# A change to a kernel

A Trainium2 kernel in raw Bass. Each change is traced through the code before it is run; then its result is given, and at the end why.

## The inputs

From the reference program:

~~~python
kernel_name = 'mk_macaron_d2_jaxref_r8_c91a48'
~~~

The reference program's inputs, by name, type and shape:

~~~text
L0_attn_x: float32 [2, 1024, 256]
L0_attn_w_qkv: float32 [6144, 256]
L0_attn_w_out: float32 [256, 2048]
L0_ffn_w_gate_up: float32 [2048, 256]
L0_ffn_w_proj: float32 [256, 1024]
L1_attn_W_Q: float32 [256, 256]
L1_attn_W_K: float32 [256, 256]
L1_attn_W_V: float32 [256, 256]
L1_ffn_gate_w: float32 [8, 256]
L1_ffn_gate_b: float32 [8]
L1_ffn_W1: float32 [8, 128, 256]
L1_ffn_W2: float32 [8, 256, 128]
L1_ffn_W3: float32 [8, 128, 256]
L1_ffn_Ws1: float32 [128, 256]
L1_ffn_Ws2: float32 [256, 128]
L1_ffn_Ws3: float32 [128, 256]
~~~

## The kernel

This version passes the check below. Parts that the changes do not touch are left out, as marked.

~~~python
import math
from collections import namedtuple
import numpy as np
import concourse.bass as bass
from concourse import mybir
from concourse.alu_op_type import AluOpType as ALU
B, S, D = 2, 1024, 256
P = 128
TT = S // P
DC = D // P
HALF = 512
NHALF = S // HALF
TPH = HALF // P
HEADS, HD = 16, 128
PAIRS = HEADS // 2
# ... lines 16 to 18 left out
NE, EI = 8, 128
NX = NE + 1
# ... lines 21 to 26 left out
GAMMA, SCALE_BASE = 0.96875, 64
# ... lines 28 to 40 left out
    scale = (vec[None, :] ** (t / f(SCALE_BASE))[:, None]).astype(f)
# ... lines 42 to 45 left out
    xpos = np.stack([x.T for x in (cos * scale, sin * scale, cos * down, sin * down)], 1).astype(f).copy()
    diff = np.arange(S)[None, :] - np.arange(P)[:, None]
    decay = np.where(diff >= 0, GAMMA ** np.maximum(diff, 0).astype(np.float64), 0.0).astype(f)
# ... lines 49 to 61 left out
        self.sem, self.stages, self.per_pair, self.per_head, self.first = sem, stages, per_pair, per_head, first
# ... lines 63 to 69 left out
    def before(self, b, stage):
        return sum(B * count for count, _ in self.stages[:stage]) + b * self.stages[stage][0]
    def in_pair(self, p, i):
        return self.first + p * self.per_pair + i
    def in_head(self, n, i):
        return n * self.per_head + i
def build_program(nc, x, w_qkv, w_out, w_gu, w_proj, W_Q, W_K, W_V, gate_w, gate_b, W1, W2, W3, Ws1, Ws2, Ws3,
                  t_rope, t_xpos, t_decay, t_small, t_ident, t_ones, t_tiles, t_ranks, out):
    f32, f32r, bf16, fp16 = mybir.dt.float32, mybir.dt.float32r, mybir.dt.bfloat16, mybir.dt.float16
    i32 = mybir.dt.int32
    ACT = mybir.ActivationFunctionType
    AX = mybir.AxisListType.X
    base = -(-nc.sbuf_base // 32) * 32
    place = {"at": base}
    size_of = {f32: 4, f32r: 4, i32: 4, bf16: 2, fp16: 2}
    def sb(name, shape, dt):
        n = size_of[dt]
        for s in shape[1:]:
            n *= s
        t = nc.alloc_sbuf_tensor_at(name, list(shape), dt, offset=place["at"])
        place["at"] += -(-n // 32) * 32
        return t
    SQ_PIECES = 16
    N_WEIGHTS, GATE, O_SHIFT = 5, 4, 24
    SIGN_BITS = -(1 << 31) + (1 << 15)
    ident = sb("ident", [P, P], f32)
    small = sb("small", [P, 32], f32)
    X = sb("X", [P, B, TT, D], f32)
# ... lines 98 to 121 left out
    o_back = sb("o_back", [P, 1], f32)
# ... lines 123 to 131 stand in the diff
    l_inv = sb("l_inv", [P, 3], f32)
    l_back = sb("l_back", [P, 3], f32)
    h_back = sb("h_back", [P, 1], f32)
    mo_back05 = sb("mo_back05", [P, 1], f32)
# ... lines 136 to 149 stand in the diff
    place["at"] = phase0
# ... lines 151 to 166 left out
        for part, groups, at in (("gu", NG_GU, of_gu), ("p", NG_P, of_p)):
# ... lines 168 to 192 left out
    w16_all = sb("w16", [P, NX * E_COLS], fp16)
    w16 = w16_all[:].rearrange("p (e h a d) -> p e h a d", e=NX, h=2, a=3)
    xpos = sb("xpos", [P, 4, S], f32)
    decay = sb("decay", [P, S], f32)
# ... lines 197 to 205 stand in the diff
    off = sb("off", [P, NE], f32)
    chosen = sb("chosen", [P, TT, NE], fp16)
# ... lines 208 to 211 left out
    rtab = sb("rtab", [P, 96], f32)
    top_scratch = place["at"]
    place["at"] = ones_at
    rank_w = sb("rank_w", [P, 2, P], fp16)
# ... lines 216 to 241 left out
        for i, (at, n) in enumerate(ats):
# ... lines 243 to 249 left out
    bo_h = sb("bo_h", [P, 2, HALF], f32)
# ... lines 251 to 256 left out
    MT = 4
    bT_hi = sb("bT_hi", [P, MT, HALF], fp16)
    bT_lo = sb("bT_lo", [P, MT, HALF], fp16)
# ... lines 260 to 312 left out
    X_STAGES = [(TT, TT), (HEADS * TT, 2 * TT), (TT, TT), (NX * TT, NX * TT), (TT, TT), (NX * TT, NX * TT)]
# ... lines 314 to 319 left out
    UNITS = SHARED[SORTED] + SHARED[DENSE] + ROUTED[:3] + TILES + ROUTED[3:]
    NUB = len(UNITS)
# ... lines 322 to 326 left out
    COMBINE_AT = {**{17 + t: (t,) for t in range(TT - 2)}, 15 + TT: (TT - 2, TT - 1)}
# ... lines 328 to 334 stand in the diff
    LOGITS, RANKS = slice(D, D + TT * NE), slice(D + TT * NE, D + (2 * TT + 1) * NE)
# ... lines 336 to 339 left out
    def added_by(n):
        return x_added.before(0, 5) + 4 * sum(u[0] != "x" for u in UNITS[:n + 1])
# ... lines 342 to 349 stand in the diff
    def xt_set(g):
# ... lines 351 to 384 left out
    SLOTS = 2 * TT
# ... lines 386 to 457 left out
    NP = B * PAIRS
    def block_done(s, body):
        done = {11: (0, 0), 15: (1, 0), 3: (2, -1), 7: (3, -1)}.get(s)
# ... lines 461 to 466 stand in the diff
        return body != "tail"
# ... lines 468 to 471 left out
    with ctx:
        def signal(name, per_b=0, per_pair=0, stages=1, per_head=0, first=0):
            parts = [(per_b // stages, per_b // stages)] * stages if isinstance(per_b, int) else per_b
            return Signal(ctx.enter_context(nc.semaphore(name)), parts, per_pair, per_head, first)
        two_banks = [ctx.enter_context(nc.psum_tensor(f"banks{i}", [P, 2 * HALF], f32)) for i in range(4)]
        bank = [two_banks[i // 2][:, (i % 2) * HALF:(i % 2 + 1) * HALF] for i in range(8)]
        consts_in = signal("consts_in")
# ... lines 479 to 488 left out
        x_added = signal("x_added", X_STAGES, SLOTS, first=B * TT)
# ... lines 490 to 503 left out
        mo_whi, mo_wlo, mo_wT_in = signal("mo_whi"), signal("mo_wlo"), signal("mo_wT_in")
        mo_logits, router_step, router_exp = (signal(n, 2 * c, stages=2) for n, c in (("mo_logits", 1), ("router_step", 20), ("router_exp", 1)))
        rows_hi, rows_lo, rank_psum, zeroed = (signal(n) for n in ("rows_hi", "rows_lo", "rank_psum", "zeroed"))
# ... lines 507 to 517 stand in the diff
            signal(n, 4) for n in ("r_even_ready", "r_odd_ready", "r_sine_odd", "r_cosine_odd", "r_sine_even", "r_cosine_even", "r_even", "r_odd"))
# ... lines 519 to 569 left out
# ... lines 570 to 576 stand in the diff
        assert sorted(DOWNS) == sorted(UPS)
# ... lines 578 to 587 left out
        def _(sp):
# ... lines 589 to 593 left out
# ... lines 594 to 600 stand in the diff
# ... lines 601 to 614 left out
            def load_for_norm(k):
# ... lines 616 to 620 left out
                for m, w in enumerate((W_Q, W_K, W_V)):
                    sp.dma_start(moe_raw[:, k % 2, m, :], w[(k - NX) * P:(k - NX + 1) * P]).then_inc(moe_in[k % 2].sem, 16)
            def load_expert(q):
                if q >= 2:
                    sp.wait_ge(mo_wlo.sem, 2 * (q - 1))
# ... lines 626 to 631 stand in the diff
# ... lines 632 to 637 left out
            sp.dma_start(xs.rearrange("(j p) c -> p j c", p=P), zeros[:].unsqueeze(1).broadcast_to([P, SLOT_TILES, 2 * D])).then_inc(xs_zero.sem, 16)
# ... lines 639 to 658 left out
            for p in range(NP):
                n = p // B
                turns = TURNS.get(body_of(p), {})
                for z in range(SLOTS):
# ... lines 663 to 676 left out
                    if z == TURN_OUT.get(body_of(p)):
# ... lines 678 to 713 stand in the diff
# ... lines 714 to 723 left out
        def _(pool):
# ... lines 725 to 730 left out
            def ffn(f, l):
                def lo(s):
                    pool.wait_ge(h_hi_done.sem, h_hi_done.in_head(f, s + 1))
                    at = (slice(None), s // FT % NHALF, s % FT, slice(None))
                    nc.gpsimd.tensor_tensor(hT_lo[at], ff_h[:, s % 3, :], fl(hT_hi[at]), ALU.subtract).then_inc(h_lo_pool.sem, 1)
# ... lines 736 to 751 left out
                for s in range(NS):
# ... lines 753 to 758 left out
                    if (f, phase, ht) == (0, 3, 5):
                        pool.wait_ge(w_norm_made.sem, 1)
                        nc.gpsimd.tensor_tensor(w_root[:], w_norm[:], neg_half[:, 0:N_WEIGHTS], ALU.pow).then_inc(w_root_made.sem, 1)
                    if ht in POOL_LO[f][phase]:
                        lo(s)
                    if ht:
                        sum_squares(s)
                    if phase and ht == SQUARES_AFTER:
# ... lines 767 to 775 stand in the diff
# ... lines 776 to 786 left out
            def attention_pair(body, base):
# ... lines 788 to 806 left out
                for s in range(SLOTS if has_slots(body) else 3):
# ... lines 808 to 823 left out
                    if has_slots(body):
                        if s == 1 and body == "first":
# ... lines 826 to 831 stand in the diff
# ... lines 832 to 903 left out
            def expert_lo(i):
                n = width(i)
                pool.wait_ge(mo_hi_done.sem, mo_hi_done.in_head(1, i + 1))
                nc.gpsimd.tensor_tensor(bT_lo[:, i % MT, 0:n], bo_h[:, i % 2, 0:n], bT_hi[:, i % MT, 0:n], ALU.subtract).then_inc(lo_pool.sem, 1)
            def last_experts(l):
# ... lines 909 to 912 left out
# ... lines 913 to 919 stand in the diff
# ... lines 920 to 930 left out
        def _(act):
# ... lines 932 to 935 left out
            def bf16_of(i):
                nc.scalar.activation(of_part(q_w, i), of_part(raw, i), copy).then_inc(w_bf16[i].sem, 1)
            def scaled(i):
                act.wait_ge(quant_step[i].sem, 2)
                to, scale = of_part(q_scaled, i), of_part(q_scale, i)
                nc.scalar.activation(to, scale.unsqueeze(2).broadcast_to([P, scale.shape[1], GROUP]), copy).then_inc(w_scaled[i].sem, 1)
            doubled_abs(0)
            doubled_abs(1)
# ... lines 944 to 950 stand in the diff
                act.wait_ge(xT_psum.sem, xT_psum.at(b, l * LN_GROUPS + half * DC + c + 1))
                nc.scalar.activation(x16[:, b, c, half, 0, :], src, copy).then_inc(xT_hi_done.sem, 1)
# ... lines 953 to 956 left out
            nc.scalar.activation(gwT[:].rearrange("p c e -> p (c e)"), bank[0][:, 0:DC * NE], copy).then_inc(setup_copied.sem, 1)
# ... lines 958 to 984 left out
            def ffn(f, l):
# ... lines 986 to 996 left out
                for s in range(NS):
# ... lines 998 to 1012 left out
                    if f == 0 and (phase, ht) in SQ_AT:
                        weights_squared(SQ_FIRST + SQ_AT.index((phase, ht)))
                    if phase in (1, 2) and ht == 6:
# ... lines 1016 to 1030 stand in the diff
                nc.scalar.activation(aT[:, m, :, 0, :], src.rearrange("p (c o) -> p c o", c=DC), copy,
                                     scale=w_inv[:, m:m + 1]).then_inc(w_hi_done.sem, 1)
# ... lines 1033 to 1059 left out
            def attention_pair(body, base):
# ... lines 1061 to 1087 left out
                def norm_squares(k):
                    act.wait_ge(moe_in[k % 2].sem, 48 * (k // 2 + 1))
                    raw = moe_raw[:, k % 2]
                    if k < NX:
                        nc.scalar.activation(raw[:, 0:2, :], raw[:, 0:2, :], ACT.Square, accum_out=l_sq[:, 0, k:k + 1]).then_inc(l_squared.sem, 1)
                        nc.scalar.activation(raw[:, 2, :], raw[:, 2, :], ACT.Square, accum_out=l_sq[:, 1, k:k + 1]).then_inc(l_squared.sem, 1)
                    else:
                        nc.scalar.activation(raw, raw, ACT.Square, accum_out=l_sq_r[:, k - NX:k - NX + 1]).then_inc(l_squared.sem, 1)
# ... lines 1096 to 1111 left out
                for s in range(SLOTS if has_slots(body) else TAIL):
# ... lines 1113 to 1123 left out
                    if split_at(body, base, s):
                        split_hi(*split_at(body, base, s))
                    if has_slots(body):
# ... lines 1127 to 1134 stand in the diff
                def pre(sig, i):
                    return sig.in_pair(0, i)
                nc.scalar.activation(rinv[:, 0:1], ident[:, 0:1], ACT.Exp)
# ... lines 1138 to 1152 left out
                attention_pair("last", NP - 1)
                attention_pair("tail", NP)
            def expert_weights_hi(q):
                if q == 0:
# ... lines 1157 to 1166 stand in the diff
                    act.wait_ge(mo_gate.sem, mo_gate.in_head(m, i + 1))
                    if i >= 2:
                        act.wait_ge(mo_h_ready.sem, mo_h_ready.in_head(m, i - 1))
                    nc.scalar.activation(mo_s[:, i % 2, :], bank[2 * (i % 2)], ACT.Silu, scale=l_back[:, 0:1]).then_inc(mo_silu.sem, 1)
                def hi(i):
                    e, c = UPS[i]
                    act.wait_ge(mo_h_ready.sem, mo_h_ready.in_head(m, i + 1))
                    nc.scalar.activation(mT_hi[:, (q0 + e) % LAG, c, :], mo_h[:, i % 2, :], copy).then_inc(mo_hi_done.sem, 1)
# ... lines 1175 to 1177 left out
                for i in range(NU):
# ... lines 1179 to 1189 left out
                    if i == 10:
# ... lines 1191 to 1198 stand in the diff
                    ln_hi(0, l + 1, 1)
            def retention_weights_hi(part):
                act.wait_ge(ret_in.sem, 16 * 3)
                if part == 2:
                    nc.scalar.activation(r_hi[:, part], r_raw[:, part], copy, scale=l_inv[:, 2:3]).then_inc(r_hi_done.sem, 1)
                    return
                raw = r_raw[:, part].rearrange("p c (i two) -> p c i two", two=2)
                for odd in range(2):
                    nc.scalar.activation(r_hi[:, part, :, odd * P:(odd + 1) * P], raw[:, :, :, odd], copy,
                                         scale=l_inv[:, 2:3]).then_inc(r_hi_done.sem, 1)
# ... lines 1209 to 1326 left out
        def _(dve):
# ... lines 1328 to 1432 left out
            def gate_weights_split():
                nc.vector.tensor_scalar(gwT_hi[:], gwT[:], w_inv[:, GATE:GATE + 1], None, ALU.mult).then_inc(gw_split.sem, 1)
                dve.wait_ge(gw_split.sem, 1)
                nc.vector.scalar_tensor_tensor(gwT_lo[:], gwT[:], w_inv[:, GATE:GATE + 1], gwT_hi[:], ALU.mult, ALU.subtract).then_inc(gw_split.sem, 1)
            def late_norm_sums():
                dve.wait_ge(l_squared.sem, N_SQUARES)
# ... lines 1439 to 1472 stand in the diff
                dve.wait_ge(silu_done.sem, silu_done.in_head(f, s + 1))
# ... lines 1474 to 1480 left out
            def ffn(f, l):
                def lo(s):
                    dve.wait_ge(h_hi_done.sem, h_hi_done.in_head(f, s + 1))
                    at = (slice(None), s // FT % NHALF, s % FT, slice(None))
                    nc.vector.tensor_tensor(hT_lo[at], ff_h[:, s % 3, :], fl(hT_hi[at]), ALU.subtract).then_inc(h_lo_done.sem, 1)
# ... lines 1486 to 1489 left out
                def add(phase, j):
# ... lines 1491 to 1495 left out
                    nc.vector.scalar_tensor_tensor(X[:, b, t, :], src[:, 0:D], inv05[:, t:t + 1], X[:, b, t, :],
                                                   ALU.mult, ALU.add).then_inc(x_added.sem, 1)
                    ln_statistics(b, l + 1, t)
                for s in range(NS):
                    phase, ht = s // FT, s % FT
                    if (f, s) == (0, 6):
                        down_weights(0)
# ... lines 1503 to 1510 stand in the diff
                        ln_lo(0, l, 1)
# ... lines 1512 to 1538 left out
                    if phase == 3:
                        if ht == 1:
# ... lines 1541 to 1548 stand in the diff
# ... lines 1549 to 1555 left out
                    if phase in (1, 2) and ht == 1:
# ... lines 1557 to 1569 stand in the diff
# ... lines 1570 to 1572 left out
                if f == 0:
                    for i in range(3):
# ... lines 1575 to 1582 stand in the diff
                    if f == 0 and j == 1:
                        ln_normalise(1, l + 1, 0)
            def weights_lo(m, src, ready):
                dve.wait_ge(w_hi_done.sem, ready)
                nc.vector.scalar_tensor_tensor(aT[:, m, :, 1, :], src.rearrange("p (c o) -> p c o", c=DC), w_inv[:, m:m + 1],
                                               aT[:, m, :, 0, :], ALU.mult, ALU.subtract).then_inc(w_lo_done.sem, 1)
# ... lines 1589 to 1609 left out
            def attention_pair(body, base):
# ... lines 1611 to 1649 left out
                for s in range(SLOTS if has_slots(body) else TAIL):
# ... lines 1651 to 1666 left out
                    for side in SIDES[body][s - 1] if s else SIDES[body_of(base - 1)][SLOTS - 1] if has_before(body) else []:
                        if body == "first" and s in AHEAD and side == AHEAD[s]:
                            continue
# ... lines 1670 to 1675 stand in the diff
# ... lines 1676 to 1683 left out
# ... lines 1684 to 1689 stand in the diff
# ... lines 1690 to 1693 left out
            def attention():
                def pre(sig, i):
                    return sig.in_pair(0, i)
                def rope_lo(j):
                    k = PRE_QKO[j]
                    part = (slice(None), 0, k // 2, slice(k % 2 * HALF, (k % 2 + 1) * HALF))
# ... lines 1700 to 1778 left out
            def experts(m, l):
# ... lines 1780 to 1801 left out
                for i in range(NU):
# ... lines 1803 to 1824 left out
                    if m == 0 and LN_AFTER < i <= LN_AFTER + 4:
                        k = i - LN_AFTER - 1
# ... lines 1827 to 1834 stand in the diff
# ... lines 1835 to 1894 left out
            def choice_weights(b):
# ... lines 1896 to 1899 left out
                done(nc.vector.tensor_reduce(wk[:, 0], weighted1, AX, ALU.add))
                done(nc.vector.tensor_reduce(wk[:, 1], weighted2, AX, ALU.add))
            def positions(b):
# ... lines 1903 to 1909 stand in the diff
                                             bounds.unsqueeze(1).broadcast_to([P, NE, NE]), ALU.is_gt))
                done(nc.vector.tensor_reduce(nt[:], over, AX, ALU.add))
                done(nc.vector.tensor_tensor(below, nt[:].unsqueeze(1).broadcast_to([P, NE, NE]), lower, ALU.mult))
                done(nc.vector.tensor_reduce(off[:], below, AX, ALU.add))
# ... lines 1914 to 1941 left out
            def last_experts(l):
                def product(i):
                    n = width(i)
                    dve.wait_ge(mo_up.sem, mo_up.in_head(1, i + 1))
                    dve.wait_ge(mo_silu.sem, mo_silu.in_head(1, i + 1))
                    if i >= 2:
# ... lines 1948 to 1960 stand in the diff
                        return
                    for i in range(2):
                        dve.wait_ge(mo_down.sem, mo_down.in_head(1, 2 * n + i + 1))
                        for j in range(2):
                            t = half * TPH + 2 * i + j
                            weight = dw[:, t, e:e + 1] if kind == "d" else mo_back05[:]
                            nc.vector.scalar_tensor_tensor(X[:, b, t, :], bank[half_bank(2 * n + i)][:, j * D:(j + 1) * D], weight,
                                                           X[:, b, t, :], ALU.mult, ALU.add).then_inc(x_added.sem, 1)
                for i in range(NUB):
# ... lines 1970 to 1977 left out
# ... lines 1978 to 1985 stand in the diff
# ... lines 1986 to 1988 left out
                    if i == 2:
                        for c in range(DC):
# ... lines 1991 to 1997 stand in the diff
                if part == 2:
                    dve.wait_ge(r_hi_done.sem, N_RET_SPLIT)
                    nc.vector.scalar_tensor_tensor(r_lo[:, part].rearrange("p c o -> p (c o)"), r_raw[:, part].rearrange("p c o -> p (c o)"),
                                                   l_inv[:, 2:3], r_hi[:, part].rearrange("p c o -> p (c o)"), ALU.mult,
                                                   ALU.subtract).then_inc(r_lo_done.sem, 1)
# ... lines 2003 to 2119 left out
        def _(pe):
# ... lines 2121 to 2125 left out
            def transpose_part(b, l, half, c, to):
                for j in range(TPH):
# ... lines 2128 to 2130 left out
                    last = nc.tensor.transpose(to[:, j * P:(j + 1) * P], XN[:, t, c * P:(c + 1) * P], ident[:])
                last.then_inc(xT_psum.sem, 1)
# ... lines 2133 to 2139 stand in the diff
            def transposed_sum(to, groups, i):
# ... lines 2141 to 2182 left out
            def ffn(f, l):
# ... lines 2184 to 2222 left out
                for s in range(NS):
# ... lines 2224 to 2229 left out
                    if s == (4 if f else 3):
                        if f:
# ... lines 2232 to 2251 stand in the diff
                        squares(phase - 1)
# ... lines 2253 to 2376 left out
            def attention():
# ... lines 2378 to 2401 left out
                attention_pair("tail", NP)
            def experts(m, l):
                q0, x0 = m * NX, x_added.before(0, l)
# ... lines 2405 to 2412 stand in the diff
                        pe.wait_ge(mo_h_ready.sem, mo_h_ready.in_head(m, i - 1))
# ... lines 2414 to 2470 left out
            def last_logits(b):
# ... lines 2472 to 2475 left out
                for t in range(TT):
                    half, rows = t // TPH, slice(t % TPH * P, (t % TPH + 1) * P)
                    for k in range(DC):
                        last = split3(bank[7][:, LOGITS][:, t * NE:(t + 1) * NE], x16[:, b, k, half, 0, rows], x16[:, b, k, half, 1, rows],
# ... lines 2480 to 2486 stand in the diff
                nc.tensor.matmul(to[:, 0:NE], earlier, of[:, 0:NE], start=True, stop=True)
# ... lines 2488 to 2692 left out
~~~

## The check

Each version is built for the chip and then run in the instruction-level simulator with its race detector on. The run must end, and the outputs must be finite and agree with the reference within bounds. A version can fail by a data race, a semaphore race, a deadlock, NaN or inf, wrong values, a read of memory that it has not written, or a refusal by the build. The simulator fills memory that was never written with NaN and refuses most reads of bytes that still belong to an earlier tile.

## Change 1, to the kernel above

~~~diff
--- before.py
+++ after.py
@@ -123,9 +123,7 @@
     l_sq = sb("l_sq", [P, 2, NX], f32)
     l_sq_r = sb("l_sq_r", [P, DC], f32)
     l_sum = sb("l_sum", [P, 3], f32)
-    l_max = sb("l_max", [3, 1], f32)
-    l_diag = sb("l_diag", [3, 3], f32)
-    l_ones = sb("l_ones", [3, P], f32)
+    l_max = sb("l_max", [P, 3], f32)
     l_norm = sb("l_norm", [P, 3], f32)
     l_root = sb("l_root", [P, 3], f32)
     l_pow = sb("l_pow", [P, 3], f32)
@@ -136,14 +134,22 @@
     rs_back = sb("rs_back", [P, 1], f32)
     moe_raw_at = place["at"]
     moe_raw = sb("moe_raw", [P, 2, 3, D], f32)
+    xn_at = place["at"]
     XN = sb("XN", [P, TT, D], f32)
     phase0 = place["at"]
+    place["at"] = xn_at
+    m16 = sb("m16", [P, 2, 2, 3, D], fp16)
+    l_all = sb("l_all", [P, P, 3], f32)
+    assert place["at"] <= phase0
+    w_rows = nc.dram_tensor("w_rows", (NX, 2, P, 3 * D), fp16, kind="Internal").ap()
+    l_rows = nc.dram_tensor("l_rows", (P, 3), f32, kind="Internal").ap()
     LAG = 4
     W_RANGE = 1024.0
     L_RANGE = 256.0
     N_NORM_LOADS = NX + DC
     N_SQUARES = 2 * NX + DC
-    N_L_SCALES = 11
+    N_L_SCALES = 10
+    N_CONSTS = 16 * 5
     ones = small[:, 0:1]
     rank = small[:, 1:1 + NE]
     neg_half = small[:, 16:16 + TT]
@@ -197,9 +203,7 @@
     r_hi = sb("r_hi", [P, 3, DC, D], fp16)
     r_lo = sb("r_lo", [P, 3, DC, D], fp16)
     scratch_at = place["at"]
-    m16 = sb("m16", [P, 2, 3, D], fp16)
     top_moe = place["at"]
-    place["at"] = scratch_at
     RO = sb("RO", [P, 8, TT, NE], f32)
     RS = [sb(f"RS{i}", [P, TT], f32) for i in range(7)]
     nt = sb("nt", [P, NE], f32)
@@ -328,7 +332,6 @@
     SCATTER_BEHIND = {0: (2,), 1: (3, 4), 2: (5, 6), 3: (7,)}
     GATHER_BEHIND = {15: (0, 1), 16: (2, 3), **{13 + t: (t,) for t in range(4, TT)}}
     TURN_BANK = [(7, 6), (7, 5)]
-    LO_BY_POOL = tuple(range(NUB))
     PICK_AFTER = 4
     ROWS_LO_AT, BEST_AFTER, SECOND_AFTER, POSITIONS_AFTER = (2, 11), 3, 8, 11
     XT_SETS = [(0,), (1, 2), (3, 4, 5)]
@@ -342,8 +345,7 @@
     def routed(b, step):
         return 2 * (N_BEST + N_WEIGHT) + b * (N_BEST + N_SECOND + N_POSITIONS + N_CHOICE) + step
     def lo_of_unit(i):
-        pooled = sum(k <= i for k in LO_BY_POOL)
-        return (lo_pool.sem, pooled) if i in LO_BY_POOL else (lo_vector.sem, i + 1 - pooled)
+        return lo_pool.sem, i + 1
     def width(i):
         kind, _, g, _ = UNITS[i]
         return GROUP_TILES[g] * P if kind == "x" else HALF
@@ -461,6 +463,18 @@
         return done if done and (body != "first" or done[1] == 0) and (body != "tail" or done[1] < 0) else None
     def pv_part(s):
         return (s - PV_LAG, 0) if s >= PV_LAG else (s - PV_LAG + SLOTS, -1)
+    NORM_PAIRS, NORM_SLOTS, SCALE_PAIR = (2, 7), (7, 9), 8
+    EXPERT_PAIRS, EXPERT_SLOTS = (9, 13), (9, 13)
+    def squares_at(p, s):
+        if NORM_PAIRS[0] <= p <= NORM_PAIRS[1] and s in NORM_SLOTS:
+            k = 2 * (p - NORM_PAIRS[0]) + NORM_SLOTS.index(s)
+            return k if k < N_NORM_LOADS else None
+        return None
+    def expert_at(p, s):
+        if EXPERT_PAIRS[0] <= p <= EXPERT_PAIRS[1] and s in EXPERT_SLOTS:
+            q = 2 * (p - EXPERT_PAIRS[0]) + EXPERT_SLOTS.index(s)
+            return q if q < NX else None
+        return None
     def body_of(p):
         return {0: "first", 1: "second", NP - 1: "last", NP: "tail"}.get(p, "odd" if p % B else "even")
     def has_slots(body):
@@ -507,11 +521,12 @@
         xs_zero, xs_in = signal("xs_zero"), signal("xs_in")
         xt_in = [signal(f"xt_in{i}") for i in range(len(XT_SETS))]
         y_copied, y_in, yg_in = signal("y_copied"), [signal(f"y_in{i}") for i in range(2)], [signal(f"yg_in{t}") for t in range(TT // 2)]
-        x_combined, lo_vector, lo_pool = signal("x_combined"), signal("lo_vector"), signal("lo_pool")
+        x_combined, lo_pool = signal("x_combined"), signal("lo_pool")
         mo_gate, mo_up, mo_silu, mo_h_ready, mo_hi_done, mo_lo_done = (
             signal(n, per_head=QUARTERS * NX) for n in ("mo_gate", "mo_up", "mo_silu", "mo_h_ready", "mo_hi_done", "mo_lo_done"))
         mo_down = signal("mo_down", per_head=2 * QUARTERS * NX)
-        l_squared, l_step, l_psum, l_rooted = (signal(n) for n in ("l_squared", "l_step", "l_psum", "l_rooted"))
+        l_squared, l_step, l_moved, l_rooted = (signal(n) for n in ("l_squared", "l_step", "l_moved", "l_rooted"))
+        w_rows_in = signal("w_rows_in")
         ret_in, tables_in = signal("ret_in"), signal("tables_in")
         r_hi_done, r_lo_done = signal("r_hi_done"), signal("r_lo_done")
         r_even_ready, r_odd_ready, r_sine_odd, r_cosine_odd, r_sine_even, r_cosine_even, r_even, r_odd = (
@@ -570,7 +585,6 @@
         LATE_DOWNS = [downs_after[i][1] for i in TWO_DOWNS]
         down_bank = [6 if n in LATE_DOWNS else 2 if n == NU - 1 else 4 for n in range(NU)]
         down_before = [max([k for k in range(n) if down_bank[k] == down_bank[n]], default=None) for n in range(NU)]
-        WEIGHTS_AFTER = {0: 2, 4: 3, 7: 4, 9: 5, 13: 6, 16: 7, 18: 8}
         LAST_OF_FIRST = down_no[NX - 1, 1]
         LN_AFTER = next(i for i in range(NU) if LAST_OF_FIRST in downs_after[i])
         assert LN_AFTER + 4 < NU
@@ -594,7 +608,6 @@
             sp.dma_start(ident[:], t_ident).then_inc(consts_in.sem, 16)
             sp.dma_start(small[:], t_small).then_inc(consts_in.sem, 16)
             sp.dma_start(ones_all[:], t_ones).then_inc(consts_in.sem, 16)
-            sp.dma_start(l_ones[:], t_ones[0:3]).then_inc(consts_in.sem, 16)
             sp.dma_start(X[:, 0], x[0].rearrange("(t p) d -> p t d", p=P)).then_inc(x_in[0].sem, 16)
             sp.dma_start(gw_raw[:], gate_w).then_inc(consts_in.sem, 16)
             sp.dma_start(gb[:], gate_b.rearrange("(a e) -> a e", a=1).broadcast_to([P, NE])).then_inc(consts_in.sem, 16)
@@ -626,6 +639,9 @@
                 else:
                     sp.wait_ge(l_squared.sem, 2 * NX + q + 1)
                 load_into(N_NORM_LOADS + q, q)
+            def store_expert(q):
+                sp.wait_ge(mo_wlo.sem, 2 * (q + 1))
+                sp.dma_start(w_rows[q].rearrange("h p c -> p h c"), m16[:, q % 2].rearrange("p h a d -> p h (a d)")).then_inc(w_rows_in.sem, 16)
             load_for_norm(0)
             load_for_norm(1)
             w_all_v = w_qkv.rearrange("(m n p) d -> m p n d", m=3, p=P)
@@ -678,36 +694,39 @@
                         turn_wo(n)
                     if p % B == 0 and z == 13 and n + 1 < PAIRS:
                         load_wo(n + 1)
-                    if p % B == 1 and p > 1 and z == 13:
-                        for k in (p - 1, p):
+                    if NORM_PAIRS[0] <= p < NORM_PAIRS[1] and z == 13:
+                        for k in (2 * (p - 1), 2 * (p - 1) + 1):
                             if k < N_NORM_LOADS:
                                 load_for_norm(k)
-                    if p == NP - 3 and z == 14:
+                    if p == NORM_PAIRS[1] and z == 15:
+                        sp.wait_ge(l_step.sem, 2)
+                        sp.dma_start(l_rows, l_sum[:]).then_inc(l_moved.sem, 16)
+                    if p == SCALE_PAIR and z == 1:
+                        sp.wait_ge(l_moved.sem, 16)
+                        sp.dma_start(l_all[:].rearrange("p r k -> p (r k)"), l_rows.rearrange("(a r) k -> a (r k)", a=1).broadcast_to([P, 3 * P])).then_inc(l_moved.sem, 16)
+                    if p == SCALE_PAIR and z == 13:
                         for q in (0, 1):
                             load_expert(q)
-            def turn_expert(e):
-                sp.wait_ge(mo_wlo.sem, 2 * (e + 1))
+                    if z in (EXPERT_SLOTS[0] + 3, EXPERT_SLOTS[1] + 2):
+                        q = expert_at(p, EXPERT_SLOTS[z != EXPERT_SLOTS[0] + 3])
+                        if q is not None:
+                            store_expert(q)
+                            if q + 2 < NX:
+                                load_expert(q + 2)
+            sp.wait_ge(x_added.sem, x_added.before(0, 2))
+            sp.wait_ge(w_rows_in.sem, 16 * NX)
+            for e in range(NX):
                 for part in range(2):
                     sp.dma_start_transpose(out=w16[:, e, part].rearrange("p a (c i) -> p (a c) i", c=DC),
-                                           in_=m16[:, part].rearrange("p a d -> p (a d)")).then_inc(mo_wT_in.sem, 16)
-            for e in range(2):
-                turn_expert(e)
-                load_expert(e + 2)
+                                           in_=w_rows[e, part]).then_inc(mo_wT_in.sem, 16)
+            for i in range(4):
+                sp.dma_start(xpos[:, i], t_xpos[:, i]).then_inc(tables_in.sem, 16)
+            sp.dma_start(decay[:], t_decay).then_inc(tables_in.sem, 16)
+            sp.dma_start(rtab[:], t_tiles).then_inc(consts_in.sem, 16)
+            sp.dma_start(rank_w[:], t_ranks).then_inc(consts_in.sem, 16)
             sp.wait_ge(x_added.sem, x_added.before(0, 3))
             for m, w in enumerate((W_Q, W_K, W_V)):
                 sp.dma_start(r_raw[:, m], w.rearrange("(c p) o -> p c o", p=P)).then_inc(ret_in.sem, 16)
-            for q in range(4, NX):
-                turn_expert(q - 2)
-                load_expert(q)
-                if q < 8:
-                    sp.dma_start(xpos[:, q - 4], t_xpos[:, q - 4]).then_inc(tables_in.sem, 16)
-                if q == 8:
-                    sp.dma_start(decay[:], t_decay).then_inc(tables_in.sem, 16)
-            for e in (NX - 2, NX - 1):
-                turn_expert(e)
-            sp.wait_ge(mo_wT_in.sem, 32 * NX)
-            sp.dma_start(rtab[:], t_tiles).then_inc(consts_in.sem, 16)
-            sp.dma_start(rank_w[:], t_ranks).then_inc(consts_in.sem, 16)
             sp.wait_ge(r_s_ready.sem, r_s_ready.at(1, len(RET_STEPS)))
             sp.wait_ge(xs_in.sem, 16 * TOPK * TT)
             for g in range(XG):
@@ -767,9 +786,6 @@
                         rsqrt_rms(phase - 1)
                     if phase == 2 and ht == 4:
                         rsqrt_ln(0, l + 1, 0)
-                    if (f, phase, ht) == (1, 1, 4):
-                        pool.wait_ge(l_step.sem, 5)
-                        nc.gpsimd.tensor_tensor(l_root[:], l_norm[:], neg_half[:, 0:3], ALU.pow).then_inc(l_rooted.sem, 1)
                 if f == 0:
                     rsqrt_ln(1, l + 1, 0)
                 rsqrt_rms(len(PHASES) - 1)
@@ -826,6 +842,9 @@
                             rope_lo(3, of)
                         for side in sides_of(s - 3) if body != "first" or s < SLOTS - 1 else []:
                             rope_lo(side.i, lambda sig, i, d=side.d: of(sig, i, d))
+                    if base == SCALE_PAIR and s == 9:
+                        pool.wait_ge(l_step.sem, 4)
+                        nc.gpsimd.tensor_tensor(l_root[:], l_norm[:], neg_half[:, 0:3], ALU.pow).then_inc(l_rooted.sem, 1)
                     if body == "last" and s == 8:
                         rsqrt_ln(0, 2, 0)
                     if body == "tail" and s == 0:
@@ -913,7 +932,7 @@
                 scatter((0,))
                 rsqrt_ln(1, l, 0)
                 scatter((1,))
-                for i in LO_BY_POOL:
+                for i in range(NUB):
                     expert_lo(i)
                     if i == 0:
                         rsqrt_ln(1, l, 1)
@@ -944,7 +963,7 @@
             scaled(0)
             bf16_of(0)
             bf16_of(1)
-            act.wait_ge(consts_in.sem, 96)
+            act.wait_ge(consts_in.sem, N_CONSTS)
             nc.scalar.activation(identb[:], ident[:], copy).then_inc(identb_made.sem, 1)
             scaled(1)
             def ln_hi_part(b, l, half, c, src):
@@ -1016,15 +1035,11 @@
                         ln_hi(1, l, phase - 1)
                     if phase == 3 and ht in (3, 7):
                         ln_hi(0, l + 1, ht // 4)
-                    if f and (phase, ht) == (3, 5):
-                        expert_weights_hi(0)
                 hi(NS - 1)
                 square(NS - 1)
                 if f == 0:
                     for i in range(3):
                         weights_hi(W_ORDER[i], bank[i], w_psum.in_head(0, i + 1))
-                else:
-                    expert_weights_hi(1)
             def weights_hi(m, src, ready):
                 act.wait_ge(w_psum.sem, ready)
                 act.wait_ge(w_scales.sem, N_SCALES)
@@ -1127,8 +1142,10 @@
                         for side in sides_of(s - 2):
                             rope_hi(side.i, of(rope_sum, side.i + 1, side.d))
                         probs_hi(s)
-                    if body == "even" and s in (7, 9) and base - 2 + (s - 7) // 2 < N_NORM_LOADS:
-                        norm_squares(base - 2 + (s - 7) // 2)
+                    if squares_at(base, s) is not None:
+                        norm_squares(squares_at(base, s))
+                    if expert_at(base, s) is not None:
+                        expert_weights_hi(expert_at(base, s))
                     if body == "tail" and s == 7:
                         silu(1, UPS_IN_TAIL - 1)
             def attention():
@@ -1157,10 +1174,10 @@
                     act.wait_ge(l_step.sem, N_L_SCALES)
                 k = N_NORM_LOADS + q
                 act.wait_ge(moe_in[k % 2].sem, 48 * (k // 2 + 1))
-                if q:
-                    act.wait_ge(mo_wT_in.sem, 32 * q)
-                nc.scalar.activation(m16[:, 0, 0:2, :], moe_raw[:, k % 2, 0:2, :], copy, scale=l_inv[:, 0:1]).then_inc(mo_whi.sem, 1)
-                nc.scalar.activation(m16[:, 0, 2, :], moe_raw[:, k % 2, 2, :], copy, scale=l_inv[:, 1:2]).then_inc(mo_whi.sem, 1)
+                if q >= 2:
+                    act.wait_ge(w_rows_in.sem, 16 * (q - 1))
+                nc.scalar.activation(m16[:, q % 2, 0, 0:2, :], moe_raw[:, k % 2, 0:2, :], copy, scale=l_inv[:, 0:1]).then_inc(mo_whi.sem, 1)
+                nc.scalar.activation(m16[:, q % 2, 0, 2, :], moe_raw[:, k % 2, 2, :], copy, scale=l_inv[:, 1:2]).then_inc(mo_whi.sem, 1)
             def experts(m, l):
                 q0 = m * NX
                 def silu(i):
@@ -1191,8 +1208,6 @@
                         router_exponential(1)
                     if m == 0 and i == NU - 2:
                         ln_hi(0, l + 1, 0)
-                    if m == 0 and i in WEIGHTS_AFTER:
-                        expert_weights_hi(WEIGHTS_AFTER[i])
                     if m == 0 and i in (14, 19, 22):
                         retention_weights_hi((14, 19, 22).index(i))
                 if m == 0:
@@ -1439,34 +1454,31 @@
                 nc.vector.tensor_reduce(l_sum[:, 0:2], l_sq[:], AX, ALU.add).then_inc(l_step.sem, 1)
                 nc.vector.tensor_tensor(l_sum[:, 2:3], l_sq_r[:, 0:1], l_sq_r[:, 1:2], ALU.add).then_inc(l_step.sem, 1)
             def late_norm_maximum():
-                dve.wait_ge(l_psum.sem, 1)
-                nc.vector.tensor_reduce(l_max[:], bank[6][0:3, 0:P], AX, ALU.max).then_inc(l_step.sem, 1)
+                dve.wait_ge(l_moved.sem, 32)
+                nc.vector.tensor_reduce(l_max[:], l_all[:].rearrange("p r k -> p k r"), AX, ALU.max).then_inc(l_step.sem, 1)
                 dve.wait_ge(l_step.sem, 3)
-                nc.vector.tensor_scalar(l_diag[:], ident[0:3, 0:3], l_max[:], None, ALU.mult).then_inc(l_step.sem, 1)
-            def late_norm_guarded():
-                dve.wait_ge(l_psum.sem, 2)
-                nc.vector.tensor_scalar(l_norm[:], bank[7][:, 0:3], 1e-30, None, ALU.max).then_inc(l_step.sem, 1)
+                nc.vector.tensor_scalar(l_norm[:], l_max[:], 1e-30, None, ALU.max).then_inc(l_step.sem, 1)
             def late_scales():
                 dve.wait_ge(l_rooted.sem, 1)
                 nc.vector.tensor_scalar(l_pow[:].bitcast(i32), l_root[:].bitcast(i32), 0x7F800000, None,
                                         ALU.bitwise_and).then_inc(l_step.sem, 1)
+                dve.wait_ge(l_step.sem, 5)
+                nc.vector.tensor_scalar(l_inv[:], l_pow[:], L_RANGE, None, ALU.mult).then_inc(l_step.sem, 1)
                 dve.wait_ge(l_step.sem, 6)
-                nc.vector.tensor_scalar(l_inv[:], l_pow[:], L_RANGE, None, ALU.mult).then_inc(l_step.sem, 1)
+                nc.vector.reciprocal(l_back[:], l_inv[:]).then_inc(l_step.sem, 1)
                 dve.wait_ge(l_step.sem, 7)
-                nc.vector.reciprocal(l_back[:], l_inv[:]).then_inc(l_step.sem, 1)
-                dve.wait_ge(l_step.sem, 8)
                 nc.vector.scalar_tensor_tensor(h_back[:], l_back[:, 0:1], 0.5 * L_RANGE, l_back[:, 0:1], ALU.mult, ALU.mult).then_inc(l_step.sem, 1)
                 nc.vector.tensor_tensor(rs_back[:], l_back[:, 2:3], l_back[:, 2:3], ALU.mult).then_inc(l_step.sem, 1)
-                dve.wait_ge(l_step.sem, 9)
+                dve.wait_ge(l_step.sem, 8)
                 nc.vector.tensor_tensor(mo_back05[:], h_back[:], l_back[:, 1:2], ALU.mult).then_inc(l_step.sem, 1)
                 dve.wait_ge(l_step.sem, N_L_SCALES)
             def expert_weights_lo(q):
                 k = N_NORM_LOADS + q
                 dve.wait_ge(mo_whi.sem, 2 * q + 1)
-                nc.vector.scalar_tensor_tensor(m16[:, 1, 0:2, :], moe_raw[:, k % 2, 0:2, :], l_inv[:, 0:1], m16[:, 0, 0:2, :], ALU.mult,
+                nc.vector.scalar_tensor_tensor(m16[:, q % 2, 1, 0:2, :], moe_raw[:, k % 2, 0:2, :], l_inv[:, 0:1], m16[:, q % 2, 0, 0:2, :], ALU.mult,
                                                ALU.subtract).then_inc(mo_wlo.sem, 1)
                 dve.wait_ge(mo_whi.sem, 2 * q + 2)
-                nc.vector.scalar_tensor_tensor(m16[:, 1, 2, :], moe_raw[:, k % 2, 2, :], l_inv[:, 1:2], m16[:, 0, 2, :],
+                nc.vector.scalar_tensor_tensor(m16[:, q % 2, 1, 2, :], moe_raw[:, k % 2, 2, :], l_inv[:, 1:2], m16[:, q % 2, 0, 2, :],
                                                ALU.mult, ALU.subtract).then_inc(mo_wlo.sem, 1)
             def product(f, s):
                 dve.wait_ge(up_ready.sem, up_ready.in_head(f, s + 1))
@@ -1503,8 +1515,6 @@
                         down_weights(2)
                     if f == 0 or s >= UPS_IN_TAIL:
                         product(f, s)
-                    if f and (phase, ht) == (1, 4):
-                        late_norm_guarded()
                     if (f, s) == (0, 0):
                         ln_normalise(0, l, 1)
                     if (f, s) == (0, 4):
@@ -1541,8 +1551,6 @@
                             ln_variance(0, l + 1, 1)
                         if ht == 3:
                             ln_lo(0, l + 1, 0)
-                        if f and ht == 6:
-                            expert_weights_lo(0)
                         if ht == 7 and f == 0:
                             ln_lo(0, l + 1, 1)
                     if f == 0 and phase == 1:
@@ -1557,13 +1565,6 @@
                         ln_variance(1, l, phase - 1)
                     if f == 0 and phase == 3 and ht == 0:
                         norm_sums()
-                    if f == 1 and phase == 0 and ht == 7:
-                        late_norm_sums()
-                    if f == 1 and phase == 1:
-                        if ht == 1:
-                            late_norm_maximum()
-                    if f == 1 and phase == 2 and ht == 2:
-                        late_scales()
                 lo(NS - 1)
                 if f == 0:
                     scales()
@@ -1575,8 +1576,6 @@
                         weights_lo(W_ORDER[i], bank[i], w_hi_done.in_head(0, i + 1))
                     gate_weights_split()
                     ln_variance(1, l + 1, 0)
-                else:
-                    expert_weights_lo(1)
                 mean_squares(len(PHASES) - 1)
                 for j in range(TPH):
                     add(len(PHASES) - 1, j)
@@ -1670,6 +1669,14 @@
                         second_part(side if s else side._replace(d=side.d - 1))
                     if s and split_at(body, base, s - 1):
                         split_lo(*split_at(body, base, s - 1))
+                    if s and expert_at(base, s - 1) is not None:
+                        expert_weights_lo(expert_at(base, s - 1))
+                    if base == NORM_PAIRS[1] and s == NORM_SLOTS[0] + 5:
+                        late_norm_sums()
+                    if base == SCALE_PAIR and s == 7:
+                        late_norm_maximum()
+                    if base == SCALE_PAIR and s == 12:
+                        late_scales()
                     if body != "tail" and block_done(s, body):
                         out_lo(*block_done(s, body))
                     if body == "first" and s in XN_TILES:
@@ -1684,6 +1691,7 @@
                     if body == "last" and s == 7:
                         ln_variance(0, 2, 0)
                     if body == "last" and s == 9:
+                        dve.wait_ge(w_rows_in.sem, 16 * NX)
                         ln_normalise(0, 2, 0)
                     if body == "tail" and s == 0:
                         ln_variance(0, 2, 1)
@@ -1827,8 +1835,6 @@
                         ln_normalise(0, l + 1, k // 2, range(2 * (k % 2), 2 * (k % 2) + 2))
                     if m == 0 and i == NU - 2:
                         ln_lo(0, l + 1, 0)
-                    if m == 0 and i in WEIGHTS_AFTER:
-                        expert_weights_lo(WEIGHTS_AFTER[i])
                     if m == 0 and i in (14, 19, 22):
                         retention_weights_lo((14, 19, 22).index(i))
                 for n in TRAILING:
@@ -1903,7 +1909,7 @@
                 done = routing_steps(b, N_BEST + N_SECOND)
                 sel2, of1, of2, score, over, below, slot, sel1 = (RO[:, i] for i in range(8))
                 bounds, lower, tile_no = rtab[:, 0:NE], rtab[:, NE:NE + NE * NE].rearrange("p (e f) -> p e f", e=NE), rtab[0:1, 72:72 + SLOT_TILES]
-                dve.wait_ge(consts_in.sem, 96 + 32)
+                dve.wait_ge(consts_in.sem, N_CONSTS + 32)
                 dve.wait_ge(rank_psum.sem, 1)
                 ranked = bank[7][:, RANKS].rearrange("p (t e) -> p t e", e=NE)
                 done(nc.vector.tensor_tensor(over, ranked[:, TT, :].unsqueeze(2).broadcast_to([P, NE, NE]),
@@ -1948,13 +1954,6 @@
                         dve.wait_ge(*lo_of_unit(i - 2))
                     nc.vector.scalar_tensor_tensor(bo_h[:, i % 2, 0:n], bank[2 * (i % 2) + 1][:, 0:n], l_pow[:, 0:1], bo_s[:, i % 2, 0:n],
                                                    ALU.mult, ALU.mult).then_inc(mo_h_ready.sem, 1)
-                def lo(i):
-                    if i in LO_BY_POOL:
-                        return
-                    n = width(i)
-                    dve.wait_ge(mo_hi_done.sem, mo_hi_done.in_head(1, i + 1))
-                    nc.vector.tensor_tensor(bT_lo[:, i % MT, 0:n], bo_h[:, i % 2, 0:n], bT_hi[:, i % MT, 0:n],
-                                            ALU.subtract).then_inc(lo_vector.sem, 1)
                 def add(n):
                     kind, b, half, e = UNITS[n]
                     if kind == "x":
@@ -1978,8 +1977,6 @@
                     if i == WEIGHTS_AT:
                         last_weights(1)
                     product(i)
-                    if i:
-                        lo(i - 1)
                     if i == 1:
                         ln_lo_part(1, l, 0, 0, bank[TURN_BANK[0][0]])
                         shifts(1, l, 1)
@@ -1991,7 +1988,6 @@
                             ln_lo_part(1, l, 1, c, bank[TURN_BANK[1][c]])
                     for t in COMBINE_AT.get(i, ()):
                         combine(t)
-                lo(NUB - 1)
                 for n in range(NUB - DOWN_LAG - 1, NUB):
                     add(n)
             def retention_weights_lo(part):
@@ -2133,7 +2129,7 @@
             def transpose_x(b, l, half, first=6):
                 for c in range(DC):
                     transpose_part(b, l, half, c, bank[first + c])
-            pe.wait_ge(consts_in.sem, 96)
+            pe.wait_ge(consts_in.sem, N_CONSTS)
             for c in range(DC):
                 last = nc.tensor.transpose(bank[0][:, c * NE:(c + 1) * NE], gw_raw[:, c * P:(c + 1) * P], ident[0:NE, 0:NE])
             last.then_inc(setup_T.sem, 1)
@@ -2232,20 +2228,12 @@
                             pe.wait_ge(x_added.sem, x_added.before(0, l))
                         transpose_x(0, l, 1)
                     if phase in (1, 2) and ht == 5:
-                        if f and phase == 1:
-                            pe.wait_ge(l_step.sem, 5)
                         transpose_x(1, l, phase - 1)
                     if phase == 3 and ht == 2:
                         transpose_x(0, l + 1, 0)
                     if phase == 3 and ht == 6:
                         x_ready(0, l + 1, 0)
                         transpose_x(0, l + 1, 1)
-                    if (f, phase, ht) == (1, 1, 0):
-                        pe.wait_ge(l_step.sem, 2)
-                        nc.tensor.transpose(bank[6][0:3, 0:P], l_sum[:], ident[:]).then_inc(l_psum.sem, 1)
-                    if (f, phase, ht) == (1, 1, 3):
-                        pe.wait_ge(l_step.sem, 4)
-                        nc.tensor.matmul(bank[7][:, 0:3], l_ones[:], l_diag[:], start=True, stop=True).then_inc(l_psum.sem, 1)
                     if phase and ht in AFTER_UP:
                         down(phase - 1, AFTER_UP[ht])
                     if phase and ht == SQUARES_AFTER:
@@ -2405,8 +2393,8 @@
                 def up(i):
                     e, c = UPS[i]
                     b, half = c // NHALF, c % NHALF
-                    if m == 0 and c == 0:
-                        pe.wait_ge(mo_wT_in.sem, 32 * (e + 1))
+                    if m == 0 and i == 0:
+                        pe.wait_ge(mo_wT_in.sem, 32 * NX)
                     if e == 0 and b:
                         x_ready(b, l, half)
                     if i >= 2:
@@ -2480,7 +2468,7 @@
                                       gwT_hi[:, k, :], gwT_lo[:, k, :], k == 0, k == DC - 1)
                 last.then_inc(mo_logits.sem, 1)
             def rank_tokens():
-                pe.wait_ge(consts_in.sem, 96 + 32)
+                pe.wait_ge(consts_in.sem, N_CONSTS + 32)
                 pe.wait_ge(router_step.sem, routed(SORTED, N_BEST + 7))
                 to, of = bank[7][:, RANKS], chosen[:].rearrange("p t e -> p (t e)")
                 earlier, every = rank_w[:, 0, :], rank_w[:, 1, :]
~~~

### Trace

1. Hunks in order.
- SBUF: `l_max` becomes [P,3]; `l_diag` and `l_ones` go. `m16` (doubled) and `l_all` are laid over `XN`. DRAM tensors `w_rows` and `l_rows` are new. `N_L_SCALES` is 10 and `N_CONSTS` is 80. The old `m16` in the scratch area goes.
- `LO_BY_POOL` and `lo_vector` go. `squares_at` and `expert_at` give the new schedule.
- Semaphores: `l_psum` goes; `l_moved` and `w_rows_in` come. `WEIGHTS_AFTER` goes.
- SP: the `l_ones` load goes. `store_expert` comes, with norm loads in pairs 2 to 6, the `l_rows` round trip in pairs 7 and 8, and expert loads and stores in pairs 8 to 13. All 18 transposes follow attention, then the table loads.
- Pool: the `l_root` power moves to pair 8 slot 9; its low-part loop covers all units.
- ACT: the squares, already in attention slots, are packed into pairs 2 to 7, and the high parts move into attention slots.
- DVE: low parts, sums, maximum and scales move there too; a wait on `w_rows_in` precedes `ln_normalise(0, 2, 0)`.
- PE: the `l_sum` transpose and the `l_ones` matmul go; one wait of `32 * NX` remains on `mo_wT_in`.

2. Space. `m16` takes 2*2*3*256*2 = 6144 bytes per partition and `l_all` 128*3*4 = 1536, together 7680. `XN` takes 8*256*4 = 8192. The assert holds, and the next address is `phase0`, as before.

3. Constants. The printed loads are ident, small, ones_all, gw_raw and gb: 5*16 = 80. The printed waits use `N_CONSTS`, and the later ones 80+32 with `rtab` and `rank_w`. The counts agree. A wait in an omitted line cannot be checked.

4. Norm squares. Pair 2 slots 7 and 9 give k = 0, 1; pair 4 gives 4, 5; pair 7 gives 10 and then None. SP loads 2, 3 at pair 2 slot 13, up to 10 at pair 6. Each load follows the squares of its buffer's previous tenant in program time. `l_squared` totals 18+2 = 20 = `N_SQUARES`. `late_norm_sums` runs at pair 7 slot 12, after k = 10 at slot 7. No cycle is visible.

5. Maximum round trip. DVE raises `l_step` to 2. SP waits for 2, stores `l_sum`, waits for `l_moved` at 16, then loads all rows into each partition, reaching 32. DVE waits for 32. The view "p k r" reduced along X gives [P,3]. Both shared increments on `l_moved` are separated by the wait at 16, so that semaphore is sound.

6. Scales. Sums 1 and 2, maximum 3, `l_norm` 4; Pool waits for 4 and raises `l_rooted`. Then `l_pow` 5, `l_inv` 6, `l_back` 7, `h_back` 8, `rs_back` 9, `mo_back05` 10. Each printed wait before a dependent read is one of 5, 6, 7, 8, matching its producer, and `N_L_SCALES` = 10 is correct. Operands are in SBUF on DVE and Pool, which is legal.

7. Expert schedule. Pair 9 slots 9 and 13 give q = 0, 1; pair 11 gives 4, 5; pair 13 slot 9 gives 8, and slot 13 gives 9, refused. DVE follows at slots 10 and 14. SP stores at z = 12 (slot index False, 9) and z = 15 (slot index True, 13). `load_expert(q + 2)` waits for `mo_wlo` at 2*(q+1), so both readers of that `moe_raw` half are done. For q = 0, 1 the loads wait for 19 and 20 squares, covering k = 9 and k = 10, the previous tenants.

8. Does the reuse of an `m16` half wait for its own store? ACT does `act.wait_ge(w_rows_in.sem, 16 * (q - 1))` for q >= 2. At q = 2 that is 16, meant to be store 0, which reads half 0. Store 0 is issued at pair 9 z = 12 and adds 16. Store 1 waits only for `mo_wlo` at 4, and its producers for q = 1 need `moe_in`, `l_step` and `mo_whi`. None of these waits on `w_rows_in`. SP itself does not wait on `w_rows_in` before store 1 either.

9. So stores 0 and 1 can be in flight together on one semaphore. The same SP queue does not close it: the Trainium skill's DMA page says that completion is not FIFO per issuing engine, and that with two DMAs in flight sharing one semaphore a wait can be met by the later one's engine increments. The value 16 can thus be reached partly or wholly by store 1 while store 0 still reads half 0.

10. Middle and end. At q = 5 the wait is 64, meant as stores 0 to 3. Store 4 follows expert 4, which waited only for 48. Store 4 can be outstanding at that wait. At q = 8 the wait is 112, meant as stores 0 to 6. The total of 144 in DVE and SP is unambiguous. By contrast `moe_in` has one semaphore per half, and the removed turn scheme waited for `32 * q`, every earlier transpose, before the next pair could be produced.

11. Can an omitted SP slot line order store 0 before store 1? `w_rows_in` is a new name, so no omitted unchanged line can wait on it.

12. `XN` over `m16`: DVE waits for 144 before `ln_normalise(0, 2, 0)` in the last pair, and the last store is in pair 13, so it cannot hang there. The `XN` readers of the first pairs precede the writes through the attention chain.

13. Transposes. `w_rows[e, part]` is [128, 768] fp16 and the output is [128, 6, 128]: 2-byte type, SBUF destination. SP first waits for 144, so the DRAM reads are ordered. They now run beside the second FFN, as do `xpos`, `decay` and `rank_w`, which sits at `ones_at`. Whether those bytes overlap live FFN buffers is decided in omitted lines. PE's single wait for 288 covers all 18 transposes.

14. Routed low parts: Pool handles every unit already in the passing version, so removing the DVE branch changes no count; `lo_of_unit` still returns `i + 1`.

15. Ranking. The layout question in step 13 is possible but unproven. The wait at 16*(q-1) on `w_rows_in`, with two unordered stores feeding it, follows from printed lines on every run and is met in pair 10. The forecast is a semaphore race, with some doubt whether the detector treats stores of one queue as ordered.

Verdict before the run: it fails with a semaphore race (chance of passing: 32 in 100).

### Result

The version passed the check. It also gave the right result on a Trainium2 chip.

## Why change 1 passed

A near version failed with a semaphore race:

~~~text
SemaphoreRace: PE (I-20617) waits for semaphore $151 mo_wT_in >= 32, which can be met by SP (I-1566) (incremented it to 16), SP (I-1567) (incremented it to 32) and also by SP (I-1582) (incremented it to 272), SP (I-1583) (incremented it to 288): on hardware the wait may pass after either.
~~~

From that version to this one:

~~~diff
--- before.py
+++ after.py
@@ -2394,6 +2394,6 @@
                     e, c = UPS[i]
                     b, half = c // NHALF, c % NHALF
-                    if m == 0 and c == 0:
-                        pe.wait_ge(mo_wT_in.sem, 32 * (e + 1))
+                    if m == 0 and i == 0:
+                        pe.wait_ge(mo_wT_in.sem, 32 * NX)
                     if e == 0 and b:
                         x_ready(b, l, half)
~~~

The easiest break is the PE wait before the first expert product. SP now issues 18 transposes, two per expert, on `mo_wT_in` with no printed wait between them. The near version waited at `32 * (e + 1)`, so its first wait was 32. The message says I-1566 and I-1567 (to 16 and 32) can meet it, and so can I-1582 and I-1583 (to 272 and 288). A partial count does not say whose transposes have landed.

This version waits once, at `i == 0`, for `32 * NX` = 288. That is every increment, so no subset or later transpose can meet it. The rule comes from the message and from the Trainium skill's DMA page, where an intermediate value does not tell which bytes have landed.

The partial wait stood in the passing kernel too. There ACT waited for `32 * q` before refilling `m16`, and SP's `turn_expert` waited on `mo_wlo`, so each expert's transposes finished before the next expert's were issued.

The partial waits on `w_rows_in` remain. ACT's wait gates expert q, whose low part gates store q, so by these gates at most the next store can be in flight beside the one meant. Nearness does not make that safe: an increment that a wait did not count is safe when it is ordered after the wait or after the increments that the wait counted. The run reported nothing here, and the printed lines show neither order for the next store.

The trace in hindsight. Step 15 went wrong. It turned the partial wait `act.wait_ge(w_rows_in.sem, 16 * (q - 1))` into a predicted report, on the assumption, held with some stated doubt, that two open stores on one semaphore are flagged. The printed gates, ACT's wait, then `mo_whi`, `mo_wlo` and `store_expert`, bound the overlap to one neighbouring store. Steps 8 to 10 never contrasted that with the ungated run of 18 transposes.

Step 9 also overstated that store 1 alone could supply 16 while store 0 still reads. Both access patterns lead with 128 partitions, so by the DMA page each store uses 16 engines, and on one engine's ring the increment for store 1 comes after the reads for store 0. A mixture of the two stores is still possible by that page. The correct chip result alone would not prove that.

Step 13 closed the PE wait in one sentence. It gave the right total, 288, but did not ask what partial waits would have done. Its worry about layout rests on omitted lines and did not show in the run.

To carry over. When DMAs once gated one by one are issued in a batch on one semaphore, recheck every partial wait on it: the full total is unambiguous. For waits that stay partial, check that each later increment is ordered after the wait or after the increments that the wait counts, or that the waiting engine already knows the counted ones landed.
